# A change to a kernel

A Trainium2 kernel in Tile. Each change is traced through the code before it is run; then its result is given, and at the end why.

## The inputs

From the reference program:

~~~python
kernel_name = 'mk_adaln_ffn_d2_seqx_r4_59dd1c'
~~~

The reference program's inputs, by name, type and shape:

~~~text
x: float32 [8, 256, 512]
itok_Bx257_0_4111: int32 [8, 257]
itok_B_37_3939: int32 [8]
itok_B_0_6: int32 [8]
L0_cond_Wq: float32 [512, 512]
L0_cond_Wk: float32 [256, 512]
L0_cond_Wv: float32 [256, 512]
L0_cond_Wo: float32 [512, 512]
L0_cond_q_norm_scale: float32 [64]
L0_cond_k_norm_scale: float32 [64]
L0_cond_k_blocks: float32 [4112, 4, 16, 64]
L0_cond_v_blocks: float32 [4112, 4, 16, 64]
L0_ffn_gate_w: float32 [8, 512]
L0_ffn_W: float32 [512, 512]
L0_ffn_atoms: float32 [64, 4096]
L0_ffn_expert_atom_weights: float32 [8, 64]
L0_ffn_importance: float32 [8, 4096]
L0_ffn_mask_idx: int32 [4096]
L1_cond_W: float32 [512, 512]
L1_cond_A: float32 [8, 16, 512]
L1_cond_Bm: float32 [8, 512, 16]
L1_cond_scalings: float32 [8]
L1_ffn_gate_w: float32 [512, 8]
L1_ffn_fc1_w: float32 [8, 512, 512]
L1_ffn_fc1_b: float32 [8, 512]
L1_ffn_fc2_w: float32 [8, 512, 512]
L1_ffn_fc2_b: float32 [8, 512]
L1_ffn_alpha: float32 [8]
~~~

## The kernel

This version passes the check below. Parts that the changes do not touch are left out, as marked.

~~~python
from contextlib import ExitStack
import concourse.bass as bass
import concourse.tile as tile
from concourse import mybir
from concourse.masks import make_identity
from concourse._compat import with_exitstack
F32 = mybir.dt.float32
I32 = mybir.dt.int32
AF = mybir.ActivationFunctionType
ALU = mybir.AluOpType
AX = mybir.AxisListType
PSUM = bass.MemoryType.PSUM
DRAM = bass.MemoryType.DRAM
P = 128
B, T, D = 8, 256, 512
N = B * T
NT = N // P
NTB = N // 512
KC = D // P
H, G, HD = 8, 4, 64
HALF = HD // 2
BLOCK, NBLK, NPOOL, WIN = 16, 257, 16 * 257, 256
NCAND = WIN // BLOCK + 1
SCALE = 256.0**-0.5
EPS = 1e-6
E = 8
NSLOT = 2 * N // P + E - 1
NS = 4096
NSC = NS // P
ATOMS = 64
SKIP = float(1 << 20)
NEG = -1e30
# ... lines 33 to 38 left out
HEAD_ORDER = [0, 2, 1, 3, 4, 6, 5, 7]
@with_exitstack
def two_layer_kernel(ctx: ExitStack, tc: tile.TileContext, io: dict, out: bass.AP):
    nc = tc.nc
    ctx.enter_context(nc.allow_non_contiguous_dma(reason="small index, scale and bias loads"))
    const = ctx.enter_context(tc.tile_pool(name="const", bufs=1))
    dram = ctx.enter_context(tc.tile_pool(name="dram", bufs=1, space=DRAM))
    kv_new = dram.tile([N, 2 * G * HD], F32, name="kv_new")
    delta_d = dram.tile([D * D + P, E], F32, name="delta_d")
    h_d = dram.tile([N + P, D], F32, name="h_d")
    g_d = dram.tile([N + P, D], F32, name="g_d")
    sums_d = [dram.tile([N + P, D], F32, name=f"sums_d{j}") for j in range(2)]
    acc_d = dram.tile([N + P, D], F32, name="acc_d")
    ident = const.tile([P, P], F32, name="ident")
    make_identity(nc, ident)
    lg0 = const.tile([P, NT, E], F32, name="lg0")
    use = const.tile([P, B], F32, name="use")
    gwb = const.tile([P, KC, B, E], F32, name="gwb")
    def routing_constants(pool):
        earlier = pool.tile([P, P], F32, name="earlier")
        nc.gpsimd.memset(earlier, 1.0)
        nc.gpsimd.affine_select(
# ... lines 61 to 64 left out
            base=0,
            pattern=[[1, P]],
            channel_multiplier=-1,
        )
        dif_i = pool.tile([P, NT * E], I32, name="dif_i")
        nc.gpsimd.iota(dif_i, pattern=[[1, NT * E]], base=0, channel_multiplier=-1)
# ... lines 71 to 81 left out
        nc.gpsimd.iota(below_i, pattern=[[1, E], [-1, E]], base=0, channel_multiplier=0)
# ... lines 83 to 86 left out
        nc.gpsimd.iota(count_i, pattern=[[1, P]], base=0, channel_multiplier=0)
# ... lines 88 to 90 left out
        nc.gpsimd.iota(tok_i, pattern=[[P, NT]], base=-N, channel_multiplier=1)
        tok = pool.tile([P, NT], F32, name="tok")
        nc.vector.tensor_copy(tok, tok_i)
        part_i = pool.tile([P, 1], I32, name="part_i")
        nc.gpsimd.iota(part_i, pattern=[[0, 1]], base=N, channel_multiplier=1)
        part = pool.tile([P, 1], F32, name="part")
        nc.vector.tensor_copy(part, part_i)
        return earlier, ahead, same_e, below_e, count, tok, part
    def route(keep, pool, psum, consts, sel, coef, tag, beside=None):
        earlier, ahead, same_e, below_e, count, tok, part = consts
# ... lines 101 to 106 left out
        nc.tensor.matmul(pn, tot.to_broadcast([P, P]), same_e, start=True, stop=True)
        prk = psum.tile([P, NT, E], F32, name="prk", tag="route_b")
        prk2 = prk.rearrange("p i e -> p (i e)")
        nc.tensor.matmul(prk2, earlier, flat_sel, start=True, stop=False)
        nc.tensor.matmul(prk2, tot.to_broadcast([P, P]), ahead, start=False, stop=True)
# ... lines 112 to 125 left out
        row = pool.tile([P, NT, E], F32, name="row")
# ... lines 127 to 135 left out
        at = pool.tile([P, NT, E], F32, name="at")
# ... lines 137 to 172 left out
        full = [P, 2 * NT, NSLOT]
# ... lines 174 to 236 left out
    def shifted_exp(pool, val, tag):
        mx = pool.tile([P, NT], F32, name=f"mx_{tag}")
# ... lines 239 to 262 left out
    def fetched(pool, rows_d, token_i, s):
        xs = pool.tile([P, D], F32, name="xs")
        nc.gpsimd.indirect_dma_start(
# ... lines 266 to 268 left out
            in_offset=bass.IndirectOffsetOnAxis(ap=token_i[:, s : s + 1], axis=0),
# ... lines 270 to 273 left out
    def turned(pool, psum, xs):
        pa = psum.tile([P, KC, P], F32, name="pa")
        for k in range(KC):
            nc.tensor.transpose(pa[:, k, :], xs[:, k * P : (k + 1) * P], ident)
# ... lines 278 to 280 left out
    def added(sum_d, token_i, s, y):
        nc.gpsimd.indirect_dma_start(
            out=sum_d,
            out_offset=bass.IndirectOffsetOnAxis(ap=token_i[:, s : s + 1], axis=0),
            in_=y,
            in_offset=None,
            bounds_check=N + P - 1,
# ... lines 288 to 295 left out
    op = ost.enter_context(tc.tile_pool(name="op", bufs=1, side="right"))
    woT = op.tile([P, KC, D], F32, name="woT")
    gwo = op.tile([P, KC, E], F32, name="gwo")
    oTs = {}
    def load_delta(half, pool, engines, tag="raw", bufs=2):
        dsrc = delta_d[: D * D, :].rearrange("(c p r) e -> c p r e", p=P, r=D)
        QD = D // 4
        for k in range(HK):
            for j in range(4):
                cols = slice(j * QD, (j + 1) * QD)
# ... lines 306 to 310 left out
    def output_rows(i, psum, pool):
        ph = psum.tile([P, D], F32, name="ph", tag="misc")
        for k in range(KC):
            nc.tensor.matmul(
                ph,
                oTs[i // 2][:, k, (i % 2) * P : (i % 2 + 1) * P],
                woT[:, k, :],
                start=(k == 0),
                stop=(k == KC - 1),
            )
# ... lines 321 to 327 stand in the diff
        idxp = att.enter_context(tc.tile_pool(name="idxp", bufs=2))
        qtp = att.enter_context(tc.tile_pool(name="qtp", bufs=3))
        kvp = [att.enter_context(tc.tile_pool(name="kvp0", bufs=1))]
        place_ap = att.enter_context(tc.tile_pool(name="place_ap", bufs=1))
        put_i = place_ap.tile([P, NSC], I32, name="put_i")
        sums = place_ap.tile([P, NSC, E + 1], F32, name="sums")
        xsrc = io["xT"].rearrange("(c p) n -> p c n", p=P)
        wsrc = io["wqkvT"].rearrange("(c p) o -> p c o", p=P)
        proj = ExitStack()
        dp = proj.enter_context(tc.tile_pool(name="dp", bufs=1))
        wkv = dp.tile([P, KC, 512], F32, name="wkv")
# ... lines 339 to 344 stand in the diff
        nc.sync.dma_start(inv, io["inv_freq"].partition_broadcast(P))
        gains = {}
        for src in ("k_scale", "q_scale"):
            gains[src] = dp.tile([P, HD], F32, name=f"gain_{src}")
            nc.sync.dma_start(gains[src], io[src].partition_broadcast(P))
        eaw = dp.tile([E, ATOMS], F32, name="eaw")
        nc.sync.dma_start(eaw, io["eaw"])
        imp = dp.tile([P, NSC, E], F32, name="imp")
        nc.sync.dma_start(imp, io["impT"].rearrange("(k p) e -> p k e", p=P))
        mcol_i = dp.tile([P, NSC], I32, name="mcol_i")
# ... lines 355 to 363 stand in the diff
        ksin = ap.tile([P, NT, HD], F32, name="ksin")
        qcos = ap.tile([P, NT, HD], F32, name="qcos")
        qsin = ap.tile([P, NT, HD], F32, name="qsin")
        lo_, hi_ = slice(0, HALF), slice(HALF, HD)
        rot = ExitStack()
        wp = rot.enter_context(tc.tile_pool(name="wp", bufs=1, side="right"))
        for src in ("k_scale", "q_scale"):
            nc.vector.tensor_scalar(gains[src], gains[src], 1.0, None, ALU.add)
        tpos_i = wp.tile([P, B, T // P], I32, name="tpos_i")
        nc.gpsimd.iota(
            tpos_i, pattern=[[0, B], [P, T // P]], base=0, channel_multiplier=1
        )
        tpos = wp.tile([P, B, T // P], F32, name="tpos")
        nc.vector.tensor_copy(tpos, tpos_i)
        nc.vector.tensor_tensor(
            tpos, tpos, kvf[:, :, None].to_broadcast([P, B, T // P]), ALU.add
        )
        trig = [P, NT, HALF]
        ang = wp.tile(trig, F32, name="ang")
        nc.vector.tensor_tensor(
            ang,
            tpos.rearrange("p b t -> p (b t)")[:, :, None].to_broadcast(trig),
            inv[:, None, :].to_broadcast(trig),
            ALU.mult,
        )
        turn = wp.tile(trig, F32, name="turn")
# ... lines 390 to 392 left out
        nc.vector.tensor_scalar(turn, turn, MAGIC, None, ALU.subtract)
# ... lines 394 to 398 left out
        wrap = wp.tile(trig, F32, name="wrap")
# ... lines 400 to 410 left out
        def with_gains(ctab, stab, src):
            g1 = gains[src][:, None, lo_].to_broadcast(trig)
            g2 = gains[src][:, None, hi_].to_broadcast(trig)
            nc.vector.tensor_tensor(ctab[:, :, lo_], cos, g1, ALU.mult)
            nc.vector.tensor_tensor(ctab[:, :, hi_], cos, g2, ALU.mult)
            nc.vector.tensor_tensor(stab[:, :, lo_], nsin, g2, ALU.mult)
            nc.vector.tensor_tensor(stab[:, :, hi_], sin, g1, ALU.mult)
        with_gains(kcos, ksin, "k_scale")
        slot0_i = ap.tile([P, B], I32, name="slot0_i")
        nc.vector.tensor_scalar(slot0_i, kv_i, 4, None, ALU.arith_shift_right)
        slot0 = ap.tile([P, B], F32, name="slot0")
        nc.vector.tensor_copy(slot0, slot0_i)
        NCK = 2 * WIN // P
        key0_i = ap.tile([P, B], I32, name="key0_i")
        nc.gpsimd.iota(key0_i, pattern=[[0, B]], base=0, channel_multiplier=1)
        nc.vector.tensor_tensor(key0_i, key0_i, kv_i, ALU.add)
# ... lines 427 to 508 stand in the diff
        )
        jf = ap.tile([P, B, NCAND], F32, name="jf")
        nc.vector.tensor_copy(jf, j_i)
        nc.vector.tensor_tensor(
            jf, jf, slot0[:, :, None].to_broadcast([P, B, NCAND]), ALU.add
        )
        tbase = ap.tile([P, B, NCAND], F32, name="tbase")
        nc.vector.scalar_tensor_tensor(
            tbase,
            jf,
            float(BLOCK),
            kvf[:, :, None].to_broadcast([P, B, NCAND]),
            ALU.mult,
            ALU.subtract,
        )
        nc.vector.tensor_scalar(
            jf, jf, float(NBLK - 1), SKIP, ALU.is_gt, ALU.mult
        )
        nc.vector.tensor_tensor(tbase, tbase, jf, ALU.add)
        code_i = ap.tile([P, B, NCAND], I32, name="code_i")
        nc.gpsimd.iota(
            code_i, pattern=[[T, B], [0, NCAND]], base=1, channel_multiplier=0
        )
        code0 = ap.tile([P, B, NCAND], F32, name="code0")
# ... lines 533 to 536 left out
        idx_old = ap.tile([P, B, NCK], I32, name="idx_old")
        idx_new = ap.tile([P, B, NCK], I32, name="idx_new")
        def find_rows(b):
            offb = off[:, b : b + 1]
            t = idxp.tile([P, NCB], F32, name="t")
            nc.vector.tensor_scalar(t, tbase_r, offb, None, ALU.add)
            nc.vector.scalar_tensor_tensor(
                t, t, float(T - 1), t, ALU.subtract, ALU.mult
            )
            nc.vector.tensor_scalar(t, t, 0.5, None, ALU.is_lt)
            which = idxp.tile([P, NCB], F32, name="which")
            nc.vector.scalar_tensor_tensor(
                which, code_r, offb, t, ALU.add, ALU.mult
            )
            m = idxp.tile([P, NCK, NCB], F32, name="m")
            for c in range(NCK):
                nc.vector.scalar_tensor_tensor(
                    m[:, c, :], cand, blk[:, b, c : c + 1], which, ALU.is_equal, ALU.mult
                )
            win = idxp.tile([P, NCK], F32, name="win")
            nc.vector.tensor_reduce(win, m, AX.X, ALU.max)
            has = idxp.tile([P, NCK], F32, name="has")
            nc.vector.tensor_scalar(has, win, 0.5, SKIP, ALU.is_gt, ALU.mult)
            old = idxp.tile([P, NCK], F32, name="old")
            nc.vector.scalar_tensor_tensor(
                old, blk[:, b, :], float(BLOCK), has, ALU.mult, ALU.add
            )
            nc.vector.tensor_scalar(idx_old[:, b, :], old, offb, None, ALU.add)
            nc.vector.tensor_tensor(win, win, has, ALU.subtract)
            nc.vector.tensor_scalar(idx_new[:, b, :], win, SKIP - 1.0, None, ALU.add)
        kv_rows = {}
        def gather_old(b):
            r = b % 3
            kv_rows[b] = [
                kvp[r // 2].tile([P, 2 * G * HD], F32, name=f"kv{r}", bufs=NCK)
                for c in range(NCK)
            ]
            gather(b, io["cache"], idx_old, NPOOL * BLOCK)
        def gather_new(b):
            gather(b, kv_new, idx_new, N)
        def gather(b, src, idx, rows):
            for c in range(NCK):
                nc.gpsimd.indirect_dma_start(
                    out=kv_rows[b][c],
                    out_offset=None,
                    in_=src,
                    in_offset=bass.IndirectOffsetOnAxis(ap=idx[:, b, c : c + 1], axis=0),
# ... lines 584 to 637 stand in the diff
            QT = qtp.tile([P, KC, T], F32, name="QT")
            for t, qr in enumerate(qrs):
                qflat = qr.rearrange("p h d -> p (h d)")
                pt = psum.tile([P, KC, P], F32, name="pt", tag=tag)
                for m in range(KC):
                    nc.tensor.transpose(
                        pt[:, m, :], qflat[:, m * P : (m + 1) * P], ident
                    )
                nc.scalar.copy(QT[:, :, t * P : (t + 1) * P], pt)
            return QT
        def add_delta(k, values):
            nc.gpsimd.indirect_dma_start(
                out=delta_d,
                out_offset=bass.IndirectOffsetOnAxis(ap=put_i[:, k : k + 1], axis=0),
                in_=values,
                in_offset=None,
                bounds_check=D * D + P - 1,
# ... lines 655 to 660 stand in the diff
            qp = proj.enter_context(tc.tile_pool(name="qp", bufs=3))
            psq = proj.enter_context(tc.tile_pool(name="psq", bufs=3, space=PSUM))
            dw = proj.enter_context(tc.tile_pool(name="dw", bufs=3))
            psd = proj.enter_context(tc.tile_pool(name="psd", bufs=3, space=PSUM))
            def keys_values(i):
                xb = blocks[i // 4]
                cols = slice((i % 4) * P, (i % 4) * P + P)
                pkv = psq.tile([P, 2 * G * HD], F32, name="pkv")
                for k in range(KC):
                    nc.tensor.matmul(
                        pkv,
                        xb[:, k, cols],
                        wkv[:, k, :],
                        start=(k == 0),
                        stop=(k == KC - 1),
# ... lines 676 to 685 stand in the diff
                    qp,
                )
                nc.scalar.dma_start(kv_new[i * P : (i + 1) * P, :], kvt)
                return rs
            def spread_base(c, part):
                QD = D // 4
                cols = slice(part * QD, (part + 1) * QD)
                w0 = dw.tile([P, QD], F32, name="w0", bufs=2)
                nc.sync.dma_start(w0, io["w0T"][c * P : (c + 1) * P, cols])
                spread = dp.tile([P, QD, E], F32, name="spread", bufs=2)
                nc.scalar.copy(spread, w0[:, :, None].to_broadcast([P, QD, E]))
# ... lines 697 to 699 left out
            zero_e = dp.tile([P, E], F32, name="zero_e")
            nc.gpsimd.memset(zero_e, 0.0)
            nc.sync.dma_start(delta_d[D * D :, :], zero_e)
            emx = dp.tile([E, 1], F32, name="emx")
            nc.vector.tensor_reduce(emx, eaw, AX.X, ALU.max, negate=True)
            esm = dp.tile([E, 1], F32, name="esm")
            nc.scalar.activation(eaw, eaw, AF.Exp, bias=emx, accum_out=esm)
            nc.vector.reciprocal(esm, esm)
            nc.vector.tensor_scalar(eaw, eaw, esm, None, ALU.mult)
            pe = psd.tile([ATOMS, E], F32, name="pe", tag="psd")
            nc.tensor.transpose(pe, eaw, ident[:E, :E])
            eawT = dp.tile([ATOMS, E], F32, name="eawT")
            nc.vector.tensor_copy(eawT, pe)
            pw = psd.tile([P, NSC, E], F32, name="pw", tag="pw", bufs=1)
            for k in range(NSC):
                if k % 8 == 0:
                    atoms = dw.tile([ATOMS, 8 * P], F32, name="atoms", bufs=1)
                    nc.sync.dma_start(atoms, io["atoms"][:, k * P : (k + 8) * P])
# ... lines 718 to 725 left out
            weighted = dp.tile([P, NSC, E], F32, name="weighted")
            nc.vector.tensor_tensor(weighted, pw, imp, ALU.mult)
            mcol = dp.tile([P, NSC], F32, name="mcol")
            nc.vector.tensor_copy(mcol, mcol_i)
            part_i = dp.tile([P, NSC], I32, name="part_i")
# ... lines 731 to 736 left out
            nc.vector.scalar_tensor_tensor(
                place, place, float(D), drow, ALU.mult, ALU.add
            )
            aside_i = dp.tile([P, NSC], I32, name="aside_i")
            nc.gpsimd.iota(aside_i, pattern=[[0, NSC]], base=D * D, channel_multiplier=1)
            aside = dp.tile([P, NSC], F32, name="aside")
            nc.vector.tensor_copy(aside, aside_i)
            nc.vector.tensor_tensor(aside, aside, place, ALU.subtract)
            below = dp.tile([P, P], F32, name="below")
            nc.gpsimd.memset(below, 1.0)
            nc.gpsimd.affine_select(
# ... lines 748 to 751 left out
                base=0,
                pattern=[[1, P]],
                channel_multiplier=-1,
            )
            def sum_same(k):
                prow = psd.tile([P, P], F32, name="prow", tag="psd")
                nc.tensor.transpose(
                    prow, mcol[:, k : k + 1].to_broadcast([P, P]), ident
                )
                same = dw.tile([P, P], F32, name="same")
# ... lines 762 to 764 left out
                before = dw.tile([P, P], F32, name="before")
# ... lines 766 to 768 left out
                psm = psd.tile([P, E + 1], F32, name="psm", tag="psd")
# ... lines 770 to 772 left out
                nc.tensor.matmul(
                    psm[:, E : E + 1], before, ones, start=True, stop=True
                )
                nc.scalar.copy(sums[:, k, :], psm)
            def find_places(ks):
                late = dw.tile([P, len(ks)], F32, name="late")
                nc.vector.tensor_scalar(
                    late, sums[:, ks[0] : ks[-1] + 1, E], 0.5, None, ALU.is_gt
                )
# ... lines 782 to 787 stand in the diff
                    rs = keys_values(i)
                if i == 2:
                    with_gains(qcos, qsin, "q_scale")
                    rot.close()
# ... lines 792 to 829 stand in the diff
        nc.gpsimd.affine_select(
            out=band,
            in_=band,
            compare_op=ALU.is_gt,
            fill=NEG,
            base=0,
            pattern=[[1, WU]],
            channel_multiplier=-1,
        )
        nc.gpsimd.affine_select(
# ... lines 840 to 842 left out
            fill=NEG,
            base=WIN,
            pattern=[[-1, WU]],
            channel_multiplier=1,
        )
        key_i = wop.tile([P, 2 * WIN], I32, name="key_i")
        nc.gpsimd.iota(key_i, pattern=[[1, 2 * WIN]], base=-WIN, channel_multiplier=0)
        keyf = wop.tile([P, 2 * WIN], F32, name="keyf")
        nc.vector.tensor_copy(keyf, key_i)
        bp = att.enter_context(tc.tile_pool(name="bp", bufs=2))
        xq = att.enter_context(tc.tile_pool(name="xq", bufs=2))
        sp = att.enter_context(tc.tile_pool(name="sp", bufs=4))
        ps_s = att.enter_context(tc.tile_pool(name="ps_s", bufs=3, space=PSUM))
        ps_p = att.enter_context(tc.tile_pool(name="ps_p", bufs=2, space=PSUM))
        ps_o = att.enter_context(tc.tile_pool(name="ps_o", bufs=3, space=PSUM))
        def queries(b):
# ... lines 859 to 865 stand in the diff
            KT = bp.tile([P, G // 2, 2 * WIN], F32, name="KT")
            for u in range(G // 2):
                pk = ps_o.tile([P, NCK, P], F32, name="pk", tag="misc")
                for c in range(NCK):
                    nc.tensor.transpose(
                        pk[:, c, :], kvs[c][:, u * P : (u + 1) * P], ident
                    )
                nc.vector.tensor_copy(KT[:, u, :], pk.rearrange("p c k -> p (c k)"))
            posb = bp.tile([P, 2 * WIN], F32, name="posb")
            nc.vector.tensor_scalar(posb, keyf, kvf[:, b : b + 1], None, ALU.add)
            nc.vector.scalar_tensor_tensor(
                posb, posb, float(NBLK * BLOCK - 1), posb, ALU.subtract, ALU.mult
            )
            mask = bp.tile([P, T // P, WU], F32, name="mask")
            for t in range(T // P):
                nc.vector.scalar_tensor_tensor(
                    mask[:, t, :],
                    posb[:, t * P : t * P + WU],
                    NEG * 1e-4,
# ... lines 885 to 889 left out
        def attend(b, t, kvs, QT, KT, mask):
            oT = oTs[b]
            for m in range(KC):
                u = m // 2
                pss = [ps_s.tile([P, WU], F32, name="ps") for r in range(2)]
                for r in range(2):
                    nc.tensor.matmul(
                        pss[r],
                        QT[r * HD : (r + 1) * HD, m, t * P : (t + 1) * P],
                        KT[r * HD : (r + 1) * HD, u, t * P : t * P + WU],
# ... lines 900 to 902 left out
                sm = sp.tile([P, 2], F32, name="sm")
                mx = sp.tile([P, 2], F32, name="mx")
                ss, pTs = [], []
                for r in range(2):
                    s = sp.tile([P, WU], F32, name="s")
                    nc.vector.tensor_tensor_reduce(
# ... lines 909 to 929 stand in the diff
                    nc.vector.tensor_scalar(s, s, sm[:, r : r + 1], None, ALU.mult)
                    pp = ps_p.tile([P, WU], F32, name="pp")
                    for c in range(3):
                        nc.tensor.transpose(
                            pp[:, c * P : (c + 1) * P], s[:, c * P : (c + 1) * P], ident
                        )
                    pT = sp.tile([P, WU], F32, name="pT")
                    nc.scalar.copy(pT, pp)
                    pTs.append(pT)
                po = ps_o.tile([P, P], F32, name="po", tag="misc")
                for c in range(3):
                    for r in range(2):
                        v0 = G * HD + (2 * u + r) * HD
                        nc.tensor.matmul(
                            po[r * HD : (r + 1) * HD, :],
                            kvs[t + c][:, v0 : v0 + HD],
# ... lines 946 to 950 left out
        def gate_rows(i):
            pg = ps_o.tile([P, E], F32, name="pg", tag="misc")
# ... lines 953 to 962 left out
        with ExitStack() as fold:
            fo = fold.enter_context(tc.tile_pool(name="fo", bufs=1))
            gw = fo.tile([P, KC, E], F32, name="gw")
            nc.sync.dma_start(gw, io["gate0T"].rearrange("(c p) e -> p c e", p=P))
            won = fo.tile([P, KC, D], F32, name="won")
            for d in range(KC):
                pw = ps_o.tile([P, KC, P], F32, name="pw", tag="misc")
                for k in range(KC):
                    nc.tensor.transpose(pw[:, k, :], woT[:, k, d * P : (d + 1) * P], ident)
                nc.scalar.copy(won[:, d, :], pw.rearrange("p c r -> p (c r)"))
            for k in range(KC):
                pgo = ps_o.tile([P, E], F32, name="pgo", tag="misc")
# ... lines 975 to 978 left out
                        gw[:, d, :],
                        start=(d == 0),
                        stop=(d == KC - 1),
                    )
                nc.scalar.copy(gwo[:, k, :], pgo)
        gather_new(1)
# ... lines 985 to 992 stand in the diff
            nc.sync.dma_start(xin, io["x"][rows, :].rearrange("(i p) d -> p i d", p=P))
            nc.sync.dma_start(sums_d[0][rows, :].rearrange("(i p) d -> p i d", p=P), xin)
            nc.any.memset(xin, 0.0)
            nc.sync.dma_start(sums_d[1][rows, :].rearrange("(i p) d -> p i d", p=P), xin)
        for b in range(B):
            kvs = kv_rows[b]
            if b + AHEAD < B:
                if b + AHEAD > 2:
                    find_rows(b + AHEAD)
                gather_old(b + AHEAD)
                gather_new(b + AHEAD)
            if b == B - 2:
                load_delta(0, xq, (nc.scalar.copy,), tag="xb", bufs=3)
# ... lines 1006 to 1012 stand in the diff
                ready = prepared(b + 1, kv_rows[b + 1])
            ks = range(BESIDE + LATER * b, min(BESIDE + LATER * (b + 1), NSC))
            if ks:
                held = bp.tile([P, 1], F32, name="held")
                nc.vector.tensor_scalar(held, ready[1][:, 0, :1], 1.0, None, ALU.is_lt)
                entries = bp.tile([P, len(ks), E], F32, name="entries")
                nc.vector.tensor_scalar(
                    entries, sums[:, ks[0] : ks[-1] + 1, :E], held, None, ALU.mult
                )
                for j, k in enumerate(ks):
                    add_delta(k, entries[:, j, :])
            attend(b, 1, kvs, QTs[b], *now)
            for i in range(2 * b, 2 * b + 2):
                gate_rows(i)
                if i < EARLY:
                    output_rows(i, ps_o, sp)
            if b + 2 < B:
                QTs[b + 2] = queries_turned(qrs, ps_o, "misc")
    def load_adapters(pool):
        wc = pool.tile([P, KC, D], F32, name="wc")
        nc.scalar.dma_start(wc, io["w1T"].rearrange("(c p) o -> p c o", p=P))
        aT = pool.tile([P, KC, P], F32, name="aT")
        nc.scalar.dma_start(aT, io["aT"].rearrange("(c p) r -> p c r", p=P))
        bT = pool.tile([P, D], F32, name="bT")
        nc.scalar.dma_start(bT, io["bT"])
        return wc, aT, bT
    def fold_gate(fold, ps_t, ps_x):
# ... lines 1040 to 1043 left out
        for dst, src in (
# ... lines 1045 to 1050 left out
        ):
            pw = ps_t.tile([P, KC, P], F32, name="pw", tag="misc")
            for k in range(KC):
                nc.tensor.transpose(pw[:, k, :], src[k], ident)
            nc.any.tensor_copy(dst, pw.rearrange("p c r -> p (c r)"))
# ... lines 1056 to 1062 left out
        nc.gpsimd.iota(own_i, pattern=[[0, 1]], base=0, channel_multiplier=1)
        nc.vector.tensor_scalar(own_i, own_i, 4, None, ALU.arith_shift_right)
        own = fold.tile([P, 1], F32, name="own")
# ... lines 1066 to 1078 left out
        for d in range(KC):
            pgw = ps_x.tile([P, E], F32, name="pgw", tag="misc")
# ... lines 1081 to 1089 left out
            pga = ps_x.tile([P, B, E], F32, name="pga", tag="misc")
# ... lines 1091 to 1093 left out
            nc.vector.tensor_tensor(
                gwb[:, d], pga, gwc[:, d, None, :].to_broadcast([P, B, E]), ALU.add
# ... lines 1096 to 1100 left out
    with ExitStack() as ffn:
        tp = ffn.enter_context(tc.tile_pool(name="tp0", bufs=1))
        lp = ffn.enter_context(tc.tile_pool(name="lp", bufs=2))
        ps_r = ffn.enter_context(tc.tile_pool(name="ps_r", bufs=1, space=PSUM))
        ps_t = ffn.enter_context(tc.tile_pool(name="ps_t", bufs=2, space=PSUM))
        ps_f = ffn.enter_context(tc.tile_pool(name="ps_f", bufs=2, space=PSUM))
        consts = routing_constants(tp)
        for i in range(EARLY, EARLY + 2):
            output_rows(i, ps_f, tp)
        sel = top2(tp, lg0, "l0")
        ex = shifted_exp(tp, lg0, "l0")
        coef0 = tp.tile([P, NT, E], F32, name="coef0")
        nc.vector.tensor_tensor(coef0, ex, sel, ALU.mult)
        normalized(tp, coef0, "l0")
        def rows_beside():
# ... lines 1116 to 1122 stand in the diff
    w1 = wp1.tile([P, KC, E, D], F32, name="w1")
    for e in range(E):
        nc.sync.dma_start(w1[:, :, e, :], io["fc1_w"][e].rearrange("(c p) o -> p c o", p=P))
    w2 = [wp1.tile([P, HK, E, D], F32, name="w2_0"), None]
    def load_second(half):
        for e in range(E):
            nc.sync.dma_start(
                w2[half][:, :, e, :],
                io["fc2_w"][e].rearrange("(c p) o -> p c o", p=P)[:, half * HK : (half + 1) * HK],
            )
    load_second(0)
    with ExitStack() as ffn:
        sx = ffn.enter_context(tc.tile_pool(name="sx0", bufs=4))
        sw = ffn.enter_context(tc.tile_pool(name="sw0", bufs=2))
        ps_a = ffn.enter_context(tc.tile_pool(name="ps_a0", bufs=2, space=PSUM))
        ps_y = ffn.enter_context(tc.tile_pool(name="ps_y0", bufs=3, space=PSUM))
        token_i, weight, owner_i = routed0
        own = {}
        AHEAD_ROWS = 3
        xs = {s: fetched(sx, h_d, token_i, s) for s in range(AHEAD_ROWS)}
        xT = {s: turned(sw, ps_a, xs.pop(s)) for s in range(2)}
        for s in range(NSLOT):
            if s % 8 == 0:
                own.update(owners(owner_i, mybir.EngineType.PE, s))
            if s + AHEAD_ROWS < NSLOT:
                xs[s + AHEAD_ROWS] = fetched(sx, h_d, token_i, s + AHEAD_ROWS)
            xsT = xT.pop(s)
            py = ps_y.tile([P, D], F32, name="py")
            for k in range(KC):
                nc.tensor.matmul(
                    py,
                    xsT[:, k, :],
                    delta[k // HK][:, k % HK, bass.ds(own[s], 1), :].rearrange("p a d -> p (a d)"),
# ... lines 1156 to 1160 left out
            added(sums_d[s % 2], token_i, s, y)
# ... lines 1162 to 1167 left out
    with ExitStack() as cond:
        xtp = cond.enter_context(tc.tile_pool(name="xtp", bufs=1, side="right"))
        x1T = xtp.tile([P, KC, N], F32, name="x1T")
        tp = cond.enter_context(tc.tile_pool(name="tp", bufs=1, side="right"))
        wc, aT, bT = load_adapters(tp)
        xab = cond.enter_context(tc.tile_pool(name="xab", bufs=2, side="right"))
        ps_t = cond.enter_context(tc.tile_pool(name="ps_t1", bufs=2, space=PSUM))
        ps_c = cond.enter_context(tc.tile_pool(name="ps_c", bufs=2, space=PSUM))
        ps_x = cond.enter_context(tc.tile_pool(name="ps_x", bufs=1, space=PSUM))
        ps_l = cond.enter_context(tc.tile_pool(name="ps_l", bufs=1, space=PSUM))
        pl = ps_l.tile([P, NT, E], F32, name="pl", tag="pl")
        def turn(i):
            part = [xin.tile([P, D], F32, name=f"part{j}") for j in range(2)]
# ... lines 1181 to 1197 left out
        with ExitStack() as read:
            xin = read.enter_context(tc.tile_pool(name="xin", bufs=4))
# ... lines 1200 to 1301 left out
            py = ps_y.tile([P, D], F32, name="py")
# ... lines 1303 to 1362 left out
):
# ... lines 1364 to 1369 left out
    wq = np.asarray(L0_cond_Wq).reshape(H, HD, D)[HEAD_ORDER].reshape(H * HD, D)
# ... lines 1371 to 1405 left out
    io = {
# ... lines 1407 to 1414 left out
~~~

## The check

Each version is built for the chip and then run in the instruction-level simulator with its race detector on. The run must end, and the outputs must be finite and agree with the reference within bounds. A version can fail by a data race, a semaphore race, a deadlock, NaN or inf, wrong values, a read of memory that it has not written, or a refusal by the build. The simulator fills memory that was never written with NaN and refuses most reads of bytes that still belong to an earlier tile. Tile gives a tile its slot at its first write; tiles of one tag take their slots in the order in which the code first writes them, while other ready work may be reordered; a deadlock over slots is found when the kernel is built.

## Change 1, to the kernel above

~~~diff
--- before.py
+++ after.py
@@ -321,7 +321,7 @@
         h = pool.tile([P, D], F32, name="h", bufs=2)
         nc.scalar.copy(h, ph)
         nc.scalar.dma_start(h_d[i * P : (i + 1) * P, :], h)
-    EARLY = 11
+    EARLY = 9
     with ExitStack() as att:
         ap = att.enter_context(tc.tile_pool(name="ap", bufs=1))
         wq = ap.tile([P, KC, 512], F32, name="wq")
@@ -339,6 +339,7 @@
         blocks = [dp.tile([P, KC, 512], F32, name=f"xb{j}") for j in range(NTB)]
         minus_half = ap.tile([P, 1], F32, name="minus_half")
         nc.gpsimd.memset(minus_half, -0.5)
+        nc.sync.dma_start(blocks[0], xsrc[:, :, :512])
         kv_i = ap.tile([P, B], I32, name="kv_i")
         nc.sync.dma_start(kv_i, io["kv_lens"].partition_broadcast(P))
         inv = dp.tile([P, HALF], F32, name="inv")
@@ -355,9 +356,8 @@
         nc.sync.dma_start(mcol_i, io["mask_idx"].rearrange("(k p) -> p k", p=P))
         for k in range(KC):
             nc.scalar.dma_start(wkv[:, k, :], wsrc[:, k, 512:])
-        for j, xb in enumerate(blocks):
-            nc.sync.dma_start(xb, xsrc[:, :, j * 512 : (j + 1) * 512])
-        nc.scalar.dma_start(wq, wsrc[:, :, :512])
+        for j in range(1, NTB):
+            nc.sync.dma_start(blocks[j], xsrc[:, :, j * 512 : (j + 1) * 512])
         kvf = ap.tile([P, B], F32, name="kvf")
         nc.vector.tensor_copy(kvf, kv_i)
         kcos = ap.tile([P, NT, HD], F32, name="kcos")
@@ -427,82 +427,118 @@
         nc.vector.tensor_scalar(key0_i, key0_i, BLOCK - 1, None, ALU.bitwise_and)
         off = ap.tile([P, B], F32, name="off")
         nc.vector.tensor_copy(off, key0_i)
-        pos_i = ap.tile([P, B, NCK], I32, name="pos_i")
-        nc.gpsimd.iota(
-            pos_i, pattern=[[0, B], [P, NCK]], base=-WIN, channel_multiplier=1
-        )
-        pos = ap.tile([P, B, NCK], F32, name="pos")
-        nc.vector.tensor_copy(pos, pos_i)
-        nc.vector.tensor_tensor(
-            pos, pos, kvf[:, :, None].to_broadcast([P, B, NCK]), ALU.add
-        )
+        NCOL = B // 2
+        part_i = ap.tile([P, 3], I32, name="part_i")
+        nc.gpsimd.iota(part_i, pattern=[[0, 3]], base=0, channel_multiplier=1)
+        nc.vector.tensor_scalar(part_i[:, 0:1], part_i[:, 0:1], 31, None, ALU.bitwise_and)
         nc.vector.tensor_scalar(
-            pos, pos, 0.0, float(NBLK * BLOCK - 1), ALU.max, ALU.min
-        )
-        nc.vector.tensor_copy(pos_i, pos)
-        slot_i = ap.tile([P, B, NCK], I32, name="slot_i")
-        nc.vector.tensor_scalar(slot_i, pos_i, 4, None, ALU.arith_shift_right)
-        row_i = ap.tile([P, B, NCK], I32, name="row_i")
-        nc.gpsimd.iota(
-            row_i, pattern=[[NBLK, B], [0, NCK]], base=0, channel_multiplier=0
-        )
-        tab_i = ap.tile([P, B, NCK], I32, name="tab_i")
-        nc.vector.tensor_tensor(tab_i, row_i, slot_i, ALU.add)
-        crow_i = ap.tile([NCAND, B], I32, name="crow_i")
-        nc.gpsimd.iota(crow_i, pattern=[[NBLK, B]], base=0, channel_multiplier=0)
-        cj_i = ap.tile([NCAND, B], I32, name="cj_i")
-        nc.gpsimd.iota(cj_i, pattern=[[0, B]], base=0, channel_multiplier=1)
-        cslot = ap.tile([NCAND, B], F32, name="cslot")
-        nc.vector.tensor_copy(cslot, cj_i)
-        nc.vector.tensor_tensor(cslot, cslot, slot0[:NCAND, :], ALU.add)
-        nc.vector.tensor_scalar(cslot, cslot, float(NBLK - 1), None, ALU.min)
-        ctab_i = ap.tile([NCAND, B], I32, name="ctab_i")
-        nc.vector.tensor_copy(ctab_i, cslot)
-        nc.vector.tensor_tensor(ctab_i, ctab_i, crow_i, ALU.add)
-        cblk_i = ap.tile([NCAND, B], I32, name="cblk_i")
-        blk_i = ap.tile([P, B, NCK], I32, name="blk_i")
-        def lookup(dst, idx):
+            part_i[:, 1:2], part_i[:, 1:2], 5, None, ALU.logical_shift_right
+        )
+        nc.vector.tensor_scalar(part_i[:, 1:2], part_i[:, 1:2], 1, None, ALU.bitwise_and)
+        nc.vector.tensor_scalar(
+            part_i[:, 2:3], part_i[:, 2:3], 6, None, ALU.logical_shift_right
+        )
+        part = ap.tile([P, 3], F32, name="part")
+        nc.vector.tensor_copy(part, part_i)
+        odd = part[:, 2:3]
+        def of_partition(name, by_batch):
+            pairs = by_batch.rearrange("p (c o) -> p o c", o=2)
+            dst = ap.tile([P, NCOL], F32, name=name)
+            nc.vector.tensor_tensor(dst, pairs[:, 1, :], pairs[:, 0, :], ALU.subtract)
+            nc.vector.scalar_tensor_tensor(
+                dst, dst, odd, pairs[:, 0, :], ALU.mult, ALU.add
+            )
+            return dst
+        kvp_f = of_partition("kvp_f", kvf)
+        look = of_partition("look", slot0)
+        offp = ap.tile([P, NCOL], F32, name="offp")
+        nc.vector.scalar_tensor_tensor(
+            offp, look, -float(BLOCK), kvp_f, ALU.mult, ALU.add
+        )
+        slots = WIN // BLOCK
+        shift = ap.tile([P, 1], F32, name="shift")
+        nc.vector.tensor_scalar(
+            shift, part[:, 1:2], float(slots), -float(slots), ALU.mult, ALU.add
+        )
+        nc.vector.tensor_tensor(shift, shift, part[:, 0:1], ALU.add)
+        nc.vector.tensor_scalar(look, look, shift, 0.0, ALU.add, ALU.max)
+        nc.vector.tensor_scalar(look, look, float(NBLK - 1), None, ALU.min)
+        row_i = ap.tile([P, NCOL], I32, name="row_i")
+        nc.gpsimd.iota(row_i, pattern=[[2 * NBLK, NCOL]], base=0, channel_multiplier=0)
+        row_f = ap.tile([P, NCOL], F32, name="row_f")
+        nc.vector.tensor_copy(row_f, row_i)
+        nc.vector.scalar_tensor_tensor(
+            row_f, odd.to_broadcast([P, NCOL]), float(NBLK), row_f, ALU.mult, ALU.add
+        )
+        nc.vector.tensor_tensor(look, look, row_f, ALU.add)
+        look_i = ap.tile([P, NCOL], I32, name="look_i")
+        nc.vector.tensor_copy(look_i, look)
+        held_i = ap.tile([P, NCOL], I32, name="held_i")
+        for c in range(NCOL):
             nc.gpsimd.indirect_dma_start(
-                out=dst,
+                out=held_i[:, c : c + 1],
                 out_offset=None,
                 in_=io["table"],
-                in_offset=bass.IndirectOffsetOnAxis(ap=idx, axis=0),
+                in_offset=bass.IndirectOffsetOnAxis(ap=look_i[:, c : c + 1], axis=0),
                 bounds_check=B * NBLK - 1,
                 oob_is_err=False,
             )
-        for b in range(B):
-            lookup(cblk_i[:, b : b + 1], ctab_i[:, b : b + 1])
+        held = ap.tile([P, NCOL], F32, name="held")
         blk = ap.tile([P, B, NCK], F32, name="blk")
-        def find_blocks(b):
-            for c in range(NCK):
-                lookup(blk_i[:, b, c : c + 1], tab_i[:, b, c : c + 1])
-        for b in range(2):
-            find_blocks(b)
-        cblk = ap.tile([NCAND, B], F32, name="cblk")
         NCB = B * NCAND
         cand = ap.tile([P, NCB], F32, name="cand")
         ones = ap.tile([P, 1], F32, name="ones")
         nc.gpsimd.memset(ones, 1.0)
-        def spread_candidates(psum, rs):
+        far_i = wp.tile([P, WIN], I32, name="far_i")
+        nc.gpsimd.iota(far_i, pattern=[[1, WIN]], base=0, channel_multiplier=0)
+        far = dp.tile([P, WIN], F32, name="far")
+        nc.vector.tensor_copy(far, far_i)
+        slot_at = ap.tile([P, 1], F32, name="slot_at")
+        nc.vector.tensor_scalar(slot_at, part[:, 0:1], float(BLOCK), None, ALU.mult)
+        nc.vector.tensor_scalar(far, far, slot_at, None, ALU.subtract)
+        def find_blocks(psum, rs):
             zero_f = idxp.tile([P, 1], F32, name="zero_f")
             nc.vector.tensor_scalar(zero_f, rs[:, :1], -1.0, None, ALU.is_lt)
-            nc.vector.tensor_scalar(cblk, cblk_i, zero_f[:NCAND], None, ALU.add)
-            each = idxp.tile([NCAND, B, NCAND], F32, name="each", tag="which")
+            nc.vector.tensor_scalar(held, held_i, zero_f, None, ALU.add)
+            each = idxp.tile([P, NCOL, 2, NCAND], F32, name="each", tag="which")
+            full = [P, NCOL, 2, NCAND]
             nc.vector.tensor_tensor(
                 each,
-                cblk[:, :, None].to_broadcast([NCAND, B, NCAND]),
-                ident[:NCAND, None, :NCAND].to_broadcast([NCAND, B, NCAND]),
+                held[:, :, None, None].to_broadcast(full),
+                ident.rearrange("p (o q) -> p o q", o=2)[:, None, :, 32 : 32 + NCAND]
+                .to_broadcast(full),
                 ALU.mult,
             )
             pc = psum.tile([P, NCB], F32, name="pc", tag="psd")
             nc.tensor.matmul(
                 pc,
-                ones[:NCAND].to_broadcast([NCAND, P]),
-                each.rearrange("p b j -> p (b j)"),
+                ones.to_broadcast([P, P]),
+                each.rearrange("p c o j -> p (c o j)"),
                 start=True,
                 stop=True,
             )
             nc.scalar.copy(cand, pc)
+            pb = psum.tile([P, B, NCK], F32, name="pb", tag="psd")
+            for col in range(NCOL):
+                near = dp.tile([P, WIN], F32, name="near", bufs=2)
+                nc.vector.tensor_scalar(
+                    near, far, offp[:, col : col + 1], None, ALU.add
+                )
+                nc.vector.scalar_tensor_tensor(
+                    near, near, float(BLOCK - 1), near, ALU.subtract, ALU.mult
+                )
+                nc.vector.tensor_scalar(near, near, 0.5, None, ALU.is_lt)
+                for c in range(NCK):
+                    for o in range(2):
+                        at = slice(o * 64 + c // 2 * 32, o * 64 + c // 2 * 32 + 32)
+                        nc.tensor.matmul(
+                            pb[:, 2 * col + o, c : c + 1],
+                            near[at, c % 2 * P : c % 2 * P + P],
+                            held[at, col : col + 1],
+                            start=True,
+                            stop=True,
+                        )
+            nc.scalar.copy(blk, pb)
         j_i = ap.tile([P, B, NCAND], I32, name="j_i")
         nc.gpsimd.iota(
             j_i, pattern=[[0, B], [1, NCAND]], base=0, channel_multiplier=0
@@ -584,54 +620,40 @@
                     bounds_check=rows - 1,
                     oob_is_err=False,
                 )
-        def rotated(i, heads, src, ctab, stab, dst, pool, keep_table=False):
-            full = [P, heads, HD]
-            sq = pool.tile(full, F32, name="sq")
+        def squares(src, heads, pool, by, eps):
+            sq = pool.tile([P, heads, HD], F32, name="sq")
             nc.scalar.activation(sq, src, AF.Square)
             rs = pool.tile([P, heads], F32, name="rs")
             nc.vector.tensor_reduce(rs, sq, AX.X, ALU.add)
-            nc.vector.tensor_scalar(rs, rs, 1.0 / HD, EPS, ALU.mult, ALU.add)
-            if keep_table:
-                nc.gpsimd.tensor_tensor(
-                    rs, rs, minus_half.to_broadcast([P, heads]), ALU.pow
-                )
-            else:
-                nc.scalar.activation(rs, rs, AF.Sqrt)
-                nc.vector.reciprocal(rs, rs)
-            xn = pool.tile(full, F32, name="xn")
-            nc.vector.tensor_tensor(
-                xn, src, rs[:, :, None].to_broadcast(full), ALU.mult
-            )
+            nc.vector.tensor_scalar(rs, rs, by, eps, ALU.mult, ALU.add)
+            return rs
+        def rotated(i, heads, src, ctab, stab, dst, pool):
+            full = [P, heads, HD]
             half = [P, heads, HALF]
             xb = pool.tile(full, F32, name="xrot", tag="sq")
             for dst_h, src_h in ((lo_, hi_), (hi_, lo_)):
                 nc.vector.tensor_tensor(
                     xb[:, :, dst_h],
-                    xn[:, :, src_h],
+                    src[:, :, src_h],
                     stab[:, i, None, dst_h].to_broadcast(half),
                     ALU.mult,
                 )
             nc.vector.tensor_tensor(
-                xn, xn, ctab[:, i, None, :].to_broadcast(full), ALU.mult
-            )
-            nc.vector.tensor_tensor(dst, xn, xb, ALU.add)
-            return rs
-        def query_rows(i, xcols, psum, tag, pool, keep_table=False, bufs=None):
+                dst, src, ctab[:, i, None, :].to_broadcast(full), ALU.mult
+            )
+            nc.vector.tensor_tensor(dst, dst, xb, ALU.add)
+        def query_rows(i, xcols, psum, tag, pool):
             pq = psum.tile([P, H * HD], F32, name="pq", tag=tag)
             for k in range(KC):
                 nc.tensor.matmul(
                     pq, xcols[:, k, :], wq[:, k, :], start=(k == 0), stop=(k == KC - 1)
                 )
-            qr = pool.tile([P, H, HD], F32, name="qr", bufs=bufs)
-            rotated(
-                i,
-                H,
-                pq.rearrange("p (h d) -> p h d", d=HD),
-                qcos,
-                qsin,
-                qr,
-                pool,
-                keep_table,
+            q3 = pq.rearrange("p (h d) -> p h d", d=HD)
+            qr = pool.tile([P, H, HD], F32, name="qr")
+            rotated(i, H, q3, qcos, qsin, qr, pool)
+            ms = squares(q3, H, pool, 1.0 / (HD * SCALE * SCALE), EPS / (SCALE * SCALE))
+            nc.gpsimd.tensor_tensor(
+                roots[:, i, :], ms, minus_half.to_broadcast([P, H]), ALU.pow
             )
             return qr
         def queries_turned(qrs, psum, tag):
@@ -655,6 +677,7 @@
                 oob_is_err=True,
                 compute_op=ALU.add,
             )
+        roots = ap.tile([P, NT, H], F32, name="roots")
         BESIDE = 6
         LATER = 5
         with proj:
@@ -676,10 +699,18 @@
                     )
                 kvt = qp.tile([P, 2 * G * HD], F32, name="kvt")
                 nc.scalar.copy(kvt[:, G * HD :], pkv[:, G * HD :])
-                rs = rotated(
+                k3 = pkv[:, : G * HD].rearrange("p (h d) -> p h d", d=HD)
+                rs = squares(k3, G, qp, 1.0 / HD, EPS)
+                nc.scalar.activation(rs, rs, AF.Sqrt)
+                nc.vector.reciprocal(rs, rs)
+                xn = qp.tile([P, G, HD], F32, name="xn")
+                nc.vector.tensor_tensor(
+                    xn, k3, rs[:, :, None].to_broadcast([P, G, HD]), ALU.mult
+                )
+                rotated(
                     i,
                     G,
-                    pkv[:, : G * HD].rearrange("p (h d) -> p h d", d=HD),
+                    xn,
                     kcos,
                     ksin,
                     kvt[:, : G * HD].rearrange("p (h d) -> p h d", d=HD),
@@ -782,6 +813,9 @@
                 span = slice(ks[0], ks[-1] + 1)
                 nc.vector.tensor_tensor(late, late, aside[:, span], ALU.mult)
                 nc.vector.tensor_tensor(put_i[:, span], place[:, span], late, ALU.add)
+            def later(tile, src, rs):
+                nc.scalar.copy(tile[:, 0, :1], rs[:, :1])
+                nc.sync.dma_start(tile, src)
             FIRST = 9
             for i in range(NT):
                 if i > 0:
@@ -792,38 +826,33 @@
                 if 1 <= i < 1 + 2 * KC:
                     for part in (0, 1):
                         spread_base((i - 1) // 2, (i - 1) % 2 * 2 + part)
+                if i == 3:
+                    later(wq, wsrc[:, :, :512], rs)
+                if i == 8:
+                    later(woT, io["woT"].rearrange("(c p) o -> p c o", p=P), rs)
                 if i == 4:
-                    spread_candidates(psd, rs)
-                if i < B - 2:
-                    find_blocks(i + 2)
-                for at, bs in ((3, slice(0, 2)), (9, slice(2, B))):
-                    if i == at:
-                        nc.gpsimd.tensor_copy(blk[:, bs, :], blk_i[:, bs, :])
-                if i in (5, 7, 11):
-                    find_rows((5, 7, 11).index(i))
-                if i == NT - 1:
-                    gather_old(0)
-                    gather_new(0)
-                    gather_old(1)
+                    find_blocks(psd, rs)
+                if i in (6, 8, 10):
+                    find_rows(i // 2 - 3)
+                if i in (9, 11):
+                    gather_old(i // 2 - 4)
                 sum_same(2 * i)
                 sum_same(2 * i + 1)
                 if i % 2 == 1:
                     find_places(range(2 * i - 2, 2 * i + 2))
                 if i >= FIRST and i - FIRST < BESIDE:
                     add_delta(i - FIRST, sums[:, i - FIRST, :E])
+            gather_new(0)
             qq = proj.enter_context(tc.tile_pool(name="qq", bufs=2, side="right"))
             QTs = {}
             for b in range(2):
                 rows = [
-                    query_rows(
-                        i, blocks[0][:, :, i * P : (i + 1) * P], psq, "pkv", qq, bufs=2
-                    )
+                    query_rows(i, blocks[0][:, :, i * P : (i + 1) * P], psq, "pkv", qq)
                     for i in range(2 * b, 2 * b + 2)
                 ]
                 QTs[b] = queries_turned(rows, psd, "psd")
         wop = att.enter_context(tc.tile_pool(name="wop", bufs=1))
         kvp.append(att.enter_context(tc.tile_pool(name="kvp1", bufs=1)))
-        nc.sync.dma_start(woT, io["woT"].rearrange("(c p) o -> p c o", p=P))
         WU = 3 * P
         band = wop.tile([P, WU], F32, name="band")
         nc.gpsimd.memset(band, 0.0)
@@ -859,7 +888,7 @@
             xb = xq.tile([P, KC, T], F32, name="xb", bufs=3)
             nc.sync.dma_start(xb, xsrc[:, :, b * T : (b + 1) * T])
             return [
-                query_rows(2 * b + t, xb[:, :, t * P : (t + 1) * P], ps_o, "misc", xq, True)
+                query_rows(2 * b + t, xb[:, :, t * P : (t + 1) * P], ps_o, "misc", xq)
                 for t in range(T // P)
             ]
         def prepared(b, kvs):
@@ -909,21 +938,26 @@
                         out=s,
                         in0=pss[r],
                         in1=mask[:, t, :],
-                        scale=-SCALE,
-                        scalar=-NEG,
+                        scale=1.0,
+                        scalar=NEG,
                         op0=ALU.add,
-                        op1=ALU.min,
+                        op1=ALU.max,
                         accum_out=mx[:, r : r + 1],
                     )
+                    ss.append(s)
+                root = roots[:, 2 * b + t, 2 * m : 2 * m + 2]
+                nc.vector.scalar_tensor_tensor(
+                    mx, mx, -1.0, root, ALU.mult, ALU.mult
+                )
+                for r in range(2):
                     nc.scalar.activation(
-                        s,
-                        s,
+                        ss[r],
+                        ss[r],
                         AF.Exp,
                         bias=mx[:, r : r + 1],
-                        scale=-1.0,
+                        scale=root[:, r : r + 1],
                         accum_out=sm[:, r : r + 1],
                     )
-                    ss.append(s)
                 nc.vector.reciprocal(sm, sm)
                 for r in range(2):
                     s = ss[r]
@@ -985,8 +1019,6 @@
         ready = prepared(0, kv_rows[0])
         zero = wop.tile([P, D], F32, name="zero")
         nc.gpsimd.memset(zero, 0.0)
-        for rest in (*sums_d, acc_d, h_d, g_d):
-            nc.sync.dma_start(rest[N:, :], zero)
         def start_sums(b):
             rows = slice(b * T, (b + 1) * T)
             xin = xq.tile([P, T // P, D], F32, name="xin", tag="xb", bufs=3)
@@ -1006,7 +1038,13 @@
             oTs[b] = op.tile([P, KC, T], F32, name="oT", bufs=4)
             if b + 2 < B:
                 qrs = queries(b + 2)
-            start_sums(b)
+            if b > 0:
+                start_sums(b - 1)
+            if b == B - 1:
+                start_sums(b)
+            if b == 1:
+                for rest in (*sums_d, acc_d, h_d, g_d):
+                    nc.sync.dma_start(rest[N:, :], zero)
             attend(b, 0, kvs, QTs[b], *ready)
             now = ready
             if b + 1 < B:
@@ -1116,7 +1154,8 @@
             for i in range(EARLY + 2, NT):
                 output_rows(i, ps_f, tp)
         routed0 = route(rp0, tp, ps_r, consts, sel, coef0, "l0", rows_beside)
-        fold_gate(tp, ps_t, ps_f)
+        fp = ffn.enter_context(tc.tile_pool(name="fp", bufs=1, side="right"))
+        fold_gate(fp, ps_t, ps_f)
         load_delta(1, lp, (nc.gpsimd.tensor_copy, nc.scalar.copy))
     ost.close()
     wp1 = ctx.enter_context(tc.tile_pool(name="wp1", bufs=1, side="right"))
~~~

### Trace

1. Hunks in order.
- `EARLY` 11 to 9: which `output_rows` run inside attention; live `oT` slots (bufs=4).
- `blocks[0]` load moves first; the `wq` load leaves the scalar queue.
- The per-key table lookups give way to four gathers into `held_i`. New tiles: `part_i`, `part`, `look`, `offp`, `shift`, `far`, `near` (bufs=2), `each` on 128 partitions. `find_blocks` adds PSUM tile `pb` (tag "psd") and 32-row matmuls.
- `rotated` loses the norm; `squares` is new; `query_rows` writes `roots[:, i, :]`.
- `roots` [P, NT, H] is allocated.
- `keys_values` normalises before `rotated`.
- `later` loads `wq` at i=3 and `woT` at i=8; `find_rows` and the gathers move.
- The old `woT` load and `keep_table` go.
- The softmax takes a max and applies `root` as scale.
- The zero fills move to b=1; `start_sums` lags one batch.
- `fold_gate` gets its own pool `fp`.

2. Layout of `held`. For partition p: j = p&31, h = (p>>5)&1, o = p>>6. `of_partition` picks batch b = 2·col+o. `shift` = 16h − 16 + j. `look` = clamp(slot0 + shift, 0, 256) + b·257, since `row_f` = 514·col + 257·o. The largest index is 7·257+256 = 2055 = `B * NBLK - 1`, so every gather lands and `held_i` is written in full. Half h=0 holds slots slot0−16+j; half h=1 holds slot0+j.

3. `cand`. The mask is `ident` column o·64+32+j for j < 17, which selects partition o·64+32+j: h=1, slot min(slot0+j, 256) of batch 2·col+o. The flat order (c o j) is b·17+j, as before. `pc` holds 136 fp32 = 544 bytes, inside one bank, and the shape of `each` has the same 136 elements per partition under tag "which". The values equal the old `cslot` lookup.

4. Values of `blk`. `far`[p,w] = w − 16j, `offp` = kv mod 16, x = w + offp − 16j. The test x(x−15) < 0.5 holds for x in 0..15, that is j = (w+offp)//16. Since w+offp ≤ 270, j ≤ 16 and exactly one j matches. For c=0,1: h=0, w = 128c+q, position kv−256+w, slot slot0−16+j. For c=2,3: h=1, w = 128(c−2)+q, position kv+w, slot slot0+j. The clamps on the slot match the old clamp on `pos` (0 and 4111>>4 = 256). The arithmetic is right if each matmul lands.

5. The `pb` matmuls on the array. `at = slice(o * 64 + c // 2 * 32, ... + 32)` slices both `near[at, ...]` and `held[at, ...]`, so K = 32, M = 128, N = 1. For col=0 the issue order is:
- c=0: o=0 rows 0–31 to `pb[:,0,0]`; o=1 rows 64–95 to `pb[:,1,0]`
- c=1: rows 0–31, then 64–95
- c=2: rows 32–63, then 96–127
- c=3: rows 32–63, then 96–127

Columns 1 to 3 repeat this into `pb[:, 2..7, :]`. The Trainium skill, page "TensorE: Matmul & The Clock Gate", states that the row tile follows the operands' start partition (0/32/64/96, all legal) and that matmuls in distinct row groups run concurrently. Each pair of neighbours here lies in different row tiles.

6. Do they share a bank? `pb = psum.tile([P, B, NCK], ...)` is 8·4·4 = 128 bytes per partition, one tile in one bank, and every matmul writes all 128 partitions, so all four quadrants. The Trainium skill, page "PSUM — Partial Sum Buffer", states that different row tiles may not access one bank at the same time, that software has to synchronise them, and that two such writes into one bank and quadrant collide: an error at four or more columns, silently wrong sums at one or two. Is anything between them? Within one col, all eight read the same finished `near` and `held`, and write disjoint columns, so no data dependency forms. Two TensorE instructions get queue order only under Tile. In-order start and end does not stop their overlap. No line puts a wait between the rows 0–31 matmul and the rows 64–95 matmul. The attention scores, by contrast, give each row tile its own `pss[r]` tile, and `po` uses column tiles. This is an unordered bank conflict, met at i = 4 with col=0, c=0.

7. The `start=True` flags on `pb` clear only written-bits; each column is written once and data of other columns stays. This adds no second fault. `near` is computed in place with equal start partitions; `offp[:, col:col+1]` is an fp32 pointer.

8. `later`. `nc.scalar.copy(tile[:, 0, :1], rs[:, :1])` then the full DMA over the same tile: a write after write that Tile orders. `rs` is returned by `keys_values`; the call for i = 0 is left out. `wq` is first read after the loop, `woT` in the fold.

9. Gather order. `find_blocks` runs at i=4; `find_rows` 0, 1, 2 at i = 6, 8, 10; `gather_old(0)` at i=9 and `gather_old(1)` at i=11, each after its `find_rows`. `gather_new(0)` follows all `kv_new` stores. `kvp[0]` serves r = 0 and 1 and exists by then.

10. `roots`. `query_rows` runs after the allocation. Rows 0..3 are written in the projection; rows 2(b+2), 2(b+2)+1 in trip b, two trips before `attend` reads them. ms = (mean+EPS)/SCALE², so root = SCALE/√(mean+EPS). `QT[r*HD.., m]` is stored head 2m+r, matching `roots[..., 2m:2m+2]`. The exponent is root·(s − max) with root > 0; masked entries go to zero. The GpSimd pow reads SBUF only. `rotated` takes one PSUM tensor input per VectorE instruction. Tag "sq" now takes `xrot` then `sq`, two tiles in a pool of bufs 2 or 3, each released after its own readers.

11. `EARLY`. `oTs[4]` stays live to row 9, and `oTs[4..7]` are four tiles on four slots; `oTs[3]` is freed by rows 6 and 7, both below 9. `range(EARLY, EARLY + 2)` and `range(EARLY + 2, NT)` cover rows 9..15.

12. `start_sums` runs for 0..6 at b = 1..7, plus 7 at b = 7; tag "xb" tiles are each consumed by their own DMAs, matmuls or ScalarE copies. The zero fills precede the feed-forward readers. The space taken by `fp`, `near` and an earlier `woT` slot cannot be summed, as the tile lists of `fold_gate` are left out.

13. Weighing. Indices, softmax, slots and first writes close. The one fault shown by printed lines is step 6: consecutive 32-row matmuls from different row tiles into the single bank of `pb`, unordered on every schedule. A build refusal over space or over the tiling would come earlier but is not shown. The forecast is that the race detector reports a PSUM bank conflict in `find_blocks`.

Verdict before the run: it fails with a data race (chance of passing: 17 in 100).

### Result

The version failed with a data race.

~~~text
PsumBankConflict: PSUM bank conflict (core 0): PE WRITE(pb_592) and the earlier PE WRITE(pb_592) both use PSUM bank 4, partitions 0-31, and nothing orders them: the earlier instruction is PE instruction #99 and engine PE is only synchronized with PE instructions through #93. PSUM collision: two Tensor Engine matmuls from different row tiles (stationary operands at SBUF partitions 0 and 64, tiling mode 32x128) write the same PSUM bank quadrant (partitions 0-127 and 0-127) without ordering. The PE array runs different row tiles of one tiling mode concurrently; on trn2 this is NRT error 1004 (PSUM_COLLISION) at 4 or more fp32 columns per matmul and silently wrong sums at 1-2 columns.
Prior Instruction I-597 :  PE Matmult out=[dt.float32@pb_592_set:[[32, 128], [1, 1]]] in=[dt.float32@held_223_set:[[4, 32], [1, 1]], dt.float32@near_593_set:[[256, 32], [1, 128]]] start_tensor_calc=True stop_tensor_calc=True tile_size=(32, 128) tile_position=(0, 0) 
Current Instruction I-598 :  PE Matmult out=[dt.float32@pb_592_set+4:[[32, 128], [1, 1]]] in=[dt.float32@held_223_set+256:[[4, 32], [1, 1]], dt.float32@near_593_set+16384:[[256, 32], [1, 128]]] start_tensor_calc=True stop_tensor_calc=True tile_size=(32, 128) tile_position=(64, 0) 
~~~

## Trying a fix

Step 6 found this. I-597 and I-598 are its col=0, c=0 pair: `held` at partitions 0 and 64, `tile_position` (0, 0) and (64, 0), outputs `pb_592` and `pb_592+4` in bank 4. Masking `held` by 32-partition group lets every matmul contract all 128 partitions, hence one row tile.

~~~diff
--- before.py
+++ after.py
@@ -519,4 +519,15 @@
             )
             nc.scalar.copy(cand, pc)
+            quad = idxp.tile([P, 4], F32, name="quad", tag="t")
+            nc.vector.tensor_reduce(
+                quad, ident.rearrange("p (g q) -> p g q", g=4), AX.X, ALU.add
+            )
+            apart = idxp.tile([P, NCOL, 4], F32, name="apart", tag="m")
+            nc.vector.tensor_tensor(
+                apart,
+                held[:, :, None].to_broadcast([P, NCOL, 4]),
+                quad[:, None, :].to_broadcast([P, NCOL, 4]),
+                ALU.mult,
+            )
             pb = psum.tile([P, B, NCK], F32, name="pb", tag="psd")
             for col in range(NCOL):
@@ -531,9 +542,9 @@
                 for c in range(NCK):
                     for o in range(2):
-                        at = slice(o * 64 + c // 2 * 32, o * 64 + c // 2 * 32 + 32)
+                        g = 2 * o + c // 2
                         nc.tensor.matmul(
                             pb[:, 2 * col + o, c : c + 1],
-                            near[at, c % 2 * P : c % 2 * P + P],
-                            held[at, col : col + 1],
+                            near[:, c % 2 * P : c % 2 * P + P],
+                            apart[:, col, g : g + 1],
                             start=True,
                             stop=True,
~~~

All 32 `pb` matmuls now use one full row tile, so queue order suffices. Group g = 2·o + c // 2 keeps exactly the former 32 partitions; the others add finite zeros. `quad` and `apart` share tags "t" and "m", whose slots `find_rows` needs anyway, so no space is added. The remaining risk is a fault in the moved gathers, `later` loads or new softmax that the early stop hid. Chance of passing: 77 in 100.

The patched version passed the check.

The run confirms that `find_blocks` no longer meets a conflict and that the moved gathers, the `later` loads and the new softmax pass with it; no hunk was tested alone, and the patched version was not run on a chip. The patch cures the fault without adding a wait between the matmuls. It gives up the overlap of 32-row matmuls in different row tiles. The printed score matmuls need no such mend, as each `pss[r]` is its own tile.

## Why change 1 failed

The rule is that of the Trainium skill, page "PSUM — Partial Sum Buffer": different row tiles may not write one bank and quadrant at once, disjoint columns included, and software must order them.

Before the change no matmul made `blk`: its values came by table lookups into `blk_i`, and the one matmul of `spread_candidates` read partitions from 0 only. The row-tiled score matmuls had a separate `pss[r]` each. On a chip (not run), one-column collisions of this kind give silently wrong sums by that page.

The trace in hindsight. Steps 5 and 6 decided it and hold. One side remark is too broad: step 10 says that tag "sq" takes `xrot` then `sq`, which fits `query_rows`, while `keys_values` calls `squares` first and so writes `sq` first. Nothing in the result turns on it. Step 12 left the space open because it rested on left-out lines, and step 8 noted the same of the call for i = 0, whose result `later` at i = 3 and i = 8 does not use. The first run settles the doubt of step 13: the build accepted both the space and the 32-row tiling. The patched version keeps the lines of steps 2, 3 and 8 to 12 and passes, so no second fault was hidden from the check.

To carry over. When a change slices matmul operands to fewer than 128 partitions so that they fall in different row tiles, list which PSUM tile each of these matmuls writes. Two row tiles of one tiling mode that write one bank and quadrant can collide even on disjoint columns, unless a wait or an explicit drain orders them. Giving each row tile its own PSUM tile, or keeping all the matmuls in one row tile as the patch does, avoids this.
